# Fused Mamba-2 mixer, MLP, mLSTM-style attention and block-quantised gated FFN

A Trainium2 kernel in raw Bass, and a series of changes to it. Each change is traced through the code, then its result is given.

The printed part of `front` runs a Mamba-2 style block over B = 8 sequences of two 128-step chunks, so T = 16 units n = C * b + c. TensorE's `decays` forms each unit's eight 128 × 128 segment matrices in PSUM banks 0 and 1, four heads to a bank. ScalarE's `exps` turns them into decays in one of four `E` buffers, GpSimd's `mask_scores` zeroes the masked part of `m.scores`, VectorE's `weights` multiplies the two in place, and TensorE's `mix` consumes the product. Each engine runs its own instruction stream, and counting semaphores such as `seg_ps`, `seg_read`, `e_ready`, `g_masked` and `m_ready` order the hand-overs. Later phases compute gates, attention and a quantised feed-forward layer on the same residual.

## The inputs

The reference program's inputs, by name, type and shape:

~~~text
x: float32 [8, 256, 256]
ctx_1024: float32 [8, 256, 256]
L0_attn_in_proj_w: float32 [1160, 256]
L0_attn_conv_w: float32 [640, 4]
L0_attn_conv_b: float32 [640]
L0_attn_dt_bias: float32 [8]
L0_attn_A_log: float32 [8]
L0_attn_D: float32 [8]
L0_attn_ssm_norm_w: float32 [512]
L0_attn_out_proj_w: float32 [256, 512]
L0_attn_rms_w: float32 [256]
L0_attn_fc1_w: float32 [2048, 256]
L0_attn_fc2_w: float32 [256, 1024]
L0_xattn_igate_w: float32 [4, 768]
L0_xattn_igate_b: float32 [4]
L0_xattn_fgate_w: float32 [4, 768]
L0_xattn_fgate_b: float32 [4]
L0_xattn_out_w: float32 [256]
L0_ffn_w_gate: float32 [704, 256]
L0_ffn_w_up: float32 [704, 256]
L0_ffn_w_down: float32 [256, 704]
~~~

## The kernel

This version passes the check below. Parts that the changes do not touch are left out, as marked.

~~~python
from contextlib import ExitStack
import concourse.bass as bass
from concourse import mybir
F32 = mybir.dt.float32
I32 = mybir.dt.int32
BF16 = mybir.dt.bfloat16
ALU = mybir.AluOpType
ACT = mybir.ActivationFunctionType
AX = mybir.AxisListType
P = 128
B, S, D = 8, 256, 256
C = S // P
T = B * C
KD = D // P
DI = 2 * D
NH, HD, NS = 8, 64, 64
CONV = 4
NCH = (DI + 2 * NS) // P
DIN = 2 * DI + 2 * NS + NH
HM = 4 * D
KM = HM // P
XH, XD = 4, 64
FF = 704
KF = -(-FF // P)
GU_ROWS = 2 * FF // P
FFN_W = GU_ROWS * D + KD * FF
QB = 16
LN_EPS = 1e-5
GRID = 1.5 * 2.0 ** 22
SHRINK = 1.0 - 2.0 ** -22
MASKED = -1e30
LEAD = 8
COUNTS = {
# ... lines 34 to 42 left out
def row(buf, i):
    return buf[:, bass.ds(i, 1), :].rearrange("p o c -> p (o c)")
def inner(ap, n):
    return ap.unsqueeze(len(ap.shape)).to_broadcast([*ap.shape, n])
def middle(ap, n):
    return ap.unsqueeze(1).to_broadcast([ap.shape[0], n, ap.shape[1]])
def carry(eng, m):
    eng.sem_inc(m.carried, 1)
def raise_counts(eng, m, phase):
    for count in m.counts[phase].values():
        eng.sem_inc(count, LEAD)
def keep_warm(pe, m, times):
    for _ in range(times):
        pe.transpose(m.bank[0][:, 0:P], m.ident[:], m.ident[:])
def depth_of(stages):
    return max(lag for _, lag in stages)
def step(units, stages, s):
    for stage, lag in stages:
        if 0 <= s - lag < units:
            stage(s - lag, (s - lag) % 2)
# ... lines 63 to 108 left out
def build(nc, a, out):
    ctx = ExitStack()
    with ctx:
        scope = [ctx]
        def sb(name, shape, dt=F32):
            return scope[-1].enter_context(nc.sbuf_tensor(name, shape, dt))
        def plain(names):
            return {n: ctx.enter_context(nc.semaphore(n)) for n in names.split()}
        ps = ctx.enter_context(nc.psum_tensor("ps", [P, 8, 512], F32))
# ... lines 118 to 149 left out
        def together(*parts):
            with ExitStack() as held, nc.Block() as m.block:
                scope.append(held)
                for part in parts:
                    part(m)
                scope.pop()
# ... lines 156 to 166 left out
def softplus_start(dve, done, x, work, sign):
    absx, part = work[0][:], work[4][:]
    dve.scalar_tensor_tensor(absx, x, -1.0, x, ALU.mult, ALU.max).then_inc(done, 1)
    dve.tensor_scalar(part, x, 0.0, None, ALU.max if sign > 0 else ALU.min).then_inc(done, 1)
def softplus_finish(dve, done, exp_done, out, work, sign, before=2):
    e, s2, acc, part = (w[:] for w in work[1:])
    n = before
    def raise_done(ins):
        nonlocal n
        n += 1
        ins.then_inc(done, 1)
    def step(ins):
        raise_done(ins)
        dve.wait_ge(done, n)
# ... lines 181 to 186 left out
    TERMS = 7
# ... lines 188 to 193 left out
class Quantiser:
# ... lines 195 to 203 left out
    STEPS = 9
    STEPS_AWAY = 8
    def step(self, k, unit, x):
# ... lines 207 to 213 left out
        if k > 0 and not (away and k == 6):
            dve.wait_ge(done, base + (k if k <= 5 or not away else k - 1))
        if k == 0:
            dve.tensor_reduce(amax, blocks(x), AX.X, ALU.max, apply_absolute_value=True).then_inc(done, 1)
        elif k == 1:
            dve.tensor_scalar(scale, amax, 1.0 / 6.0, 1e-12, ALU.mult, ALU.max).then_inc(done, 1)
        elif k == 2:
            dve.reciprocal(inv, scale).then_inc(done, 1)
        elif k == 3:
            dve.scalar_tensor_tensor(blocks(v), inner(inv, QB), SHRINK, blocks(x), ALU.mult, ALU.mult).then_inc(done, 1)
# ... lines 224 to 233 left out
        else:
            dve.scalar_tensor_tensor(blocks(x), blocks(v), -1.0, inner(scale, QB), ALU.mult, ALU.mult).then_inc(done, 1)
def masks(pool, m, filled, selected):
    pool.memset(m.ident[:], 0.0)
# ... lines 238 to 245 left out
    def diagonal(t):
        return pool.affine_select(out=t, in_=t, pattern=[[-1, P]], compare_op=ALU.not_equal, fill=1.0,
                                  base=0, channel_multiplier=1)
    def not_after(t, fill):
        return pool.affine_select(out=t, in_=t, pattern=[[1, P]], compare_op=ALU.is_ge, fill=fill,
                                  base=0, channel_multiplier=-1)
# ... lines 252 to 255 left out
    pool.affine_select(out=m.gt[:], in_=m.gt[:], pattern=[[-1, P]], compare_op=ALU.is_gt, fill=0.0,
                       base=0, channel_multiplier=1).then_inc(selected, 1)
def after(eng, count, value):
    if value > 0:
        eng.wait_ge(count, value)
def on(stage, unit, *args, n=B):
    if 0 <= unit < n:
        stage(unit, *args)
def front(m):
    nc, sb, bank = m.nc, m.sb, m.bank
    SCAN, MLP = 9, 18
    STEPS = MLP + B + 3
    PAD = CONV - 1
    TAPPED = 6
    ORDER = [4, 0, 1, 2, 3]
    PAIRS = KM // 2
# ... lines 272 to 286 left out
    E = [[e_conv, e_own[:]], [e_w_in[:, 0, :], e_w_in[:, 1, :]]]
# ... lines 288 to 302 left out
    rstd = sb("ln_rstd", [P, B, C])
    neg_a = sb("neg_a", [P, NH])
    ms = sb("ms", [P, B, C])
    rs = sb("rs", [P, B, C])
# ... lines 307 to 312 left out
    W = T * NH
# ... lines 314 to 318 left out
    both = over_segs("cs", [P, 2, P])
    rest = over_segs("cs_rest", [P, 2, P])
    pieces = over_segs("cs_pieces", [P, 3 * P]).bitcast(BF16).rearrange("p (g k t) -> p g k t", g=2, k=3)
    rows_dram = nc.dram_tensor("segment_rows", (W, 6, P), BF16).ap()
    stationary = segs[:, 0:1024].bitcast(BF16).rearrange("p (r e) -> p r e", r=2)
    moving = segs[:, 1024:2048].bitcast(BF16).rearrange("p (r e) -> p r e", r=2)
    FLOOR, ON_GRID = -200.0, 1.5 * 2.0 ** 15
    ROWS_IN = 4 * 16
    over_z = carver(m.zs[:].rearrange("p t e -> p (t e)"))
    over_x = carver(m.xs[:].rearrange("p t e -> p (t e)"))
    w_fc2 = over_z("w_fc2", [P, KM, D])
    m.ffn_w = over_z("ffn_w", [P, FFN_W])
    gate = over_x("gate", [P, 2, 2 * S])
    hid = over_x("hid", [P, 2, KM, S])
    q = over_x("q", [P, C, D])
    kT = over_x("kT", [P, 2, KD, S])
    UNIT = FFN_W // B
    s = m.plain(
        "tap_ready filled selected pads_clear w_in_in taps_in later_in "
        "ln_stats ln_mv ln_ve ln_rstd u_ready u_ps uT_ready dt_ps sp_dve sp_act sp_exp da_ready da_ps cs_step "
        "pieces_ready segs_kept segs_set seg_stored decays_kept xbc_ps xpad_ready conv_step conv_ready silu_ready "
        "xsT_ps xs_saved z_ps z_saved g_ps g_saved g_masked e_ready "
        "seg_ps seg_read m_ready dtx_ready edtx_ready y_ps dx_ready off_ready y_off y_sum yg_ready ms_ready ms_mean "
        "rs_ready ygT_ps ygT_ready o_ps u2_ready ms2_ready ms2_mean rs2_ready xn_ready xnT_ps xnT_ready "
        "weights_scaled weights_summed")
    x_in = [m.plain(f"x_in{b}")[f"x_in{b}"] for b in range(B)]
    rows_in = [m.plain(f"rows_in{r}")[f"rows_in{r}"] for r in range(2)]
    g = m.plain(
        "wq_step x_u k_in0 k_in1 fc1_ps gate_ready hid_ready fc2_ps x1_ready q_stats q_mv_ready q_ve_ready "
        "q_rstd_ready q_ready qT_ps qT_ready gates_ps gates_saved ffn_w_in fc2_in")
    k_in = (g["k_in0"], g["k_in1"])
    wq = Quantiser(nc.vector, g["wq_step"], "wq", over_z, UNIT, lead=0)
    TAPS = [(m.conv_w, "conv_w"), (m.conv_b, "conv_b"), (m.head_c, "head_c")]
    LATER = [(m.norm_w, "norm_w"), (m.rms_w, "rms_w"), (m.w_out, "w_out"), (m.gate_w, "gate_w"),
             (m.gate_b, "gate_b"), (m.out_w, "out_w"), (m.w_fc1, "w_fc1")]
    block = m.block
    @block.sync
    def _(sp):
        src = m.a["x"].rearrange("(t p) d -> p t d", p=P)
        for b in range(B):
            here = slice(C * b, C * (b + 1))
            sp.dma_start(m.x_res[:, here, :], src[:, here, :]).then_inc(x_in[b], 16)
            if b == 1:
# ... lines 362 to 370 left out
        for n in range(T):
            r = n % 2
            after(sp, s["seg_ps"], 2 * (n - 1))
            for half in range(2):
                src = rows_dram[n * NH:(n + 1) * NH, 3 * half:3 * half + 3, :].rearrange("h k t -> k h t")
                to = 6 * half
                sp.dma_start(moving[to:to + 3, r, :].rearrange("k (h t) -> k h t", h=NH), src)\
                  .then_inc(rows_in[r], 16)
                sp.dma_start(stationary[to + 3:to + 6, r, :].rearrange("k (h t) -> k h t", h=NH), src)\
                  .then_inc(rows_in[r], 16)
        sp.wait_ge(s["ygT_ps"], T)
        sp.wait_ge(s["ms_ready"], T)
        sp.dma_start(w_fc2, m.a["w_fc2"]).then_inc(g["fc2_in"], 16)
        sp.dma_start(m.ffn_w, m.a["ffn_w"]).then_inc(g["ffn_w_in"], 16)
        for b in range(B):
            after(sp, g["gates_ps"], b - 1)
            sp.dma_start(kT[:, b % 2, :, :], m.a["ctxT"][:, :, b * S:(b + 1) * S]).then_inc(k_in[b % 2], 16)
    @block.gpsimd
    def _(pool):
        pool.memset(ones, 1.0)
        masks(pool, m, s["filled"], s["selected"])
        def rstds(b):
            pool.wait_ge(s["ln_mv"], b + 1)
            pool.tensor_scalar(ve[:, b, :], mv[:, b, :, 1], LN_EPS, None, ALU.add).then_inc(s["ln_ve"], 1)
            pool.wait_ge(s["ln_ve"], b + 1)
            pool.tensor_tensor(rstd[:, b, :], ve[:, b, :], m.minus_half[:, 0:C], ALU.pow).then_inc(s["ln_rstd"], 1)
        def sum_weights():
            pool.wait_ge(s["later_in"], 16 * len(LATER))
            pool.tensor_tensor(m.gate_kv[:], m.gate_w[:, KD:2 * KD, :], m.gate_w[:, 2 * KD:, :], ALU.add)\
                .then_inc(s["weights_summed"], 1)
        def mask_scores(b):
            pool.wait_ge(s["g_saved"], b + 1)
            for block in (0, 2):
                tile = m.scores[:, b, block * P:(block + 1) * P]
                last = pool.affine_select(out=tile, in_=tile, pattern=[[1, P]], compare_op=ALU.is_ge, fill=0.0,
                                          base=0, channel_multiplier=-1)
            last.then_inc(s["g_masked"], 1)
        def skips(b):
            for c in range(C):
                n = C * b + c
                pool.wait_ge(s["xs_saved"], n + 1)
                pool.wait_ge(s["g_ps"], B)
                after(pool, s["yg_ready"], n - 1)
                pool.tensor_tensor(heads(dx[:, c, :]), heads(m.xs[:, n, :]), inner(m.head_c[:, 2, :], HD), ALU.mult)\
                    .then_inc(s["dx_ready"], 1)
        def norm_gate(b):
            pool.wait_ge(s["ms_ready"], C * (b + 1))
            pool.tensor_scalar(ms[:, b, :], ms[:, b, :], 1.0 / DI, LN_EPS, ALU.mult, ALU.add).then_inc(s["ms_mean"], 1)
            pool.wait_ge(s["ms_mean"], b + 1)
            pool.tensor_tensor(rs[:, b, :], ms[:, b, :], m.minus_half[:, 0:C], ALU.pow).then_inc(s["rs_ready"], 1)
        def norm_sum(b):
            pool.wait_ge(s["ms2_ready"], C * (b + 1))
            pool.tensor_scalar(ms2[:, b, :], ms2[:, b, :], 1.0 / D, LN_EPS, ALU.mult, ALU.add)\
                .then_inc(s["ms2_mean"], 1)
            pool.wait_ge(s["ms2_mean"], b + 1)
            pool.tensor_tensor(rs2[:, b, :], ms2[:, b, :], m.minus_half[:, 0:C], ALU.pow).then_inc(s["rs2_ready"], 1)
        def q_rstds(b):
            pool.wait_ge(g["q_mv_ready"], b + 1)
            pool.tensor_scalar(q_ve[:, b, :], q_mv[:, b, :, 1], LN_EPS, None, ALU.add).then_inc(g["q_ve_ready"], 1)
            pool.wait_ge(g["q_ve_ready"], b + 1)
            pool.tensor_tensor(q_rstd[:, b, :], q_ve[:, b, :], m.minus_half[:, 0:C], ALU.pow)\
                .then_inc(g["q_rstd_ready"], 1)
        def add_mamba(b):
            pool.wait_ge(s["u2_ready"], b + 1)
            here = slice(C * b, C * (b + 1))
            pool.tensor_tensor(m.x_res[:, here, :], m.x_res[:, here, :], m.u_res[:, here, :], ALU.add)\
                .then_inc(g["x_u"], 1)
        for k in range(STEPS):
            on(rstds, 2 * k)
            on(rstds, 2 * k + 1)
            if k == 4:
                sum_weights()
            on(mask_scores, k - 3)
            on(skips, k - SCAN - 1)
            on(norm_gate, k - SCAN - 2)
            on(norm_sum, k - SCAN - 4)
            on(add_mamba, k - MLP)
            on(q_rstds, k - MLP - 1)
    @block.tensor
    def _(pe):
        def turn_u(b):
            pe.wait_ge(s["u_ready"], b + 1)
            after(pe, s["uT_ready"], b)
            for kk in range(KD):
                for c in range(C):
                    last = pe.transpose(bank[0][:, kk * S + c * P:kk * S + (c + 1) * P],
                                        m.u_res[:, C * b + c, kk * P:(kk + 1) * P], m.ident[:])
            last.then_inc(s["u_ps"], 1)
        def turned_u(b, kk):
            return m.xnT[:, b, kk * S:(kk + 1) * S]
        def time_steps(j):
            pe.wait_ge(s["w_in_in"], 16 * KD)
            pe.wait_ge(s["uT_ready"], 2 * j + 2)
            for n in range(4 * j, 4 * j + 4):
                for kk in range(KD):
                    last = pe.matmul(bank[7][:, n * NH:(n + 1) * NH],
                                     turned_u(n // C, kk)[:, (n % C) * P:(n % C + 1) * P],
                                     w_in[:, kk, DIN - NH:DIN], start=(kk == 0), stop=(kk == KD - 1))
            last.then_inc(s["dt_ps"], 1)
        def sum_steps():
            pe.wait_ge(s["da_ready"], 1)
            pe.wait_ge(s["selected"], 2)
            pe.matmul(bank[7][:, P:2 * P], m.gt[:], flat(m.da[:]), start=True, stop=True)
            pe.matmul(bank[7][:, 2 * P:3 * P], m.le[:], flat(m.da[:]), start=True, stop=True)
            pe.transpose(bank[7][:, 3 * P:4 * P], flat(m.da[:]), m.ident[:]).then_inc(s["da_ps"], 1)
        def channels(b, tiles):
# ... lines 477 to 486 left out
        def rows(b, c):
            after(pe, s["z_saved"], C * b + c - 1)
            for kk in range(KD):
                last = pe.matmul(bank[3 + c][:], turned_u(b, kk)[:, c * P:(c + 1) * P], w_in[:, kk, 0:DI],
                                 start=(kk == 0), stop=(kk == KD - 1))
            last.then_inc(s["z_ps"], 1)
        def score(b):
            pe.wait_ge(s["silu_ready"], NCH * b + 1)
            after(pe, s["g_saved"], b)
            p = b % 2
            pe.matmul(bank[6][:, 0:S], bF[:, p, 0:P], cF[:, p, :], start=True, stop=True)
            pe.matmul(bank[6][:, S:S + P], bF[:, p, P:S], cF[:, p, P:S], start=True,
                      stop=True).then_inc(s["g_ps"], 1)
        def turn_x(b, c):
            pe.wait_ge(s["silu_ready"], NCH * b + NCH)
            after(pe, s["xs_saved"], C * b + c)
            for k in range(DI // P):
                last = pe.transpose(bank[5][:, k * P:(k + 1) * P], xF[:, b % 2, k, c * P:(c + 1) * P], m.ident[:])
            last.then_inc(s["xsT_ps"], 1)
        def decays(b, c):
            n = C * b + c
            r = n % 2
            pe.wait_ge(rows_in[r], ROWS_IN * (n // 2 + 1))
            pe.wait_ge(s["xpad_ready"], NCH * B)
            pe.wait_ge(s["selected"], 2)
            for half in range(2):
                after(pe, s["seg_read"], 2 * n + half - 1)
                for h in range(4):
                    cols = slice((4 * half + h) * P, (4 * half + h + 1) * P)
                    last = pe.matmul(bank[half][:, h * P:(h + 1) * P], stationary[:, r, cols], moving[:, r, cols],
                                     start=True, stop=True)
                last.then_inc(s["seg_ps"], 1)
        def mix(b, c):
            n, p = C * b + c, b % 2
            pe.wait_ge(s["m_ready"], n + 1)
            pe.wait_ge(s["dtx_ready"], b + 1)
            if c == 1:
                pe.wait_ge(s["z_saved"], T)
            after(pe, s["y_sum"], n - 1)
            for h in range(NH):
                last = pe.matmul(bank[2 + c][:, h * HD:(h + 1) * HD], E[p][c][:, h * P:(h + 1) * P],
                                 dtx[:, p, c, h * HD:(h + 1) * HD], start=True, stop=True)
            if c == 1:
                pe.wait_ge(s["edtx_ready"], b + 1)
                after(pe, s["off_ready"], b)
                last = pe.matmul(bank[4][:], m.scores[:, b, P:2 * P], edtx[:, p, :], start=True, stop=True)
            last.then_inc(s["y_ps"], 1)
        def turn(b, c):
            n = C * b + c
            pe.wait_ge(s["yg_ready"], n + 1)
            pe.wait_ge(s["xs_saved"], T)
            after(pe, s["ygT_ready"], n)
            for k in range(DI // P):
                last = pe.transpose(bank[5][:, k * P:(k + 1) * P], m.zs[:, n, k * P:(k + 1) * P], m.ident[:])
            last.then_inc(s["ygT_ps"], 1)
        def project_out(b, c):
            pe.wait_ge(s["weights_scaled"], 1)
            pe.wait_ge(s["g_saved"], B)
            pe.wait_ge(s["ygT_ready"], C * b + c + 1)
            after(pe, s["u2_ready"], b)
# ... lines 547 to 559 left out
        def fc1(b, pair):
            n, r = PAIRS * b + pair, pair % 2
            pe.wait_ge(s["xnT_ready"], b + 1)
            pe.wait_ge(s["later_in"], 16 * len(LATER))
            pe.wait_ge(s["seg_read"], 2 * T)
            pe.wait_ge(s["y_sum"], T - 1 + r)
            after(pe, g["hid_ready"], n - 1)
# ... lines 567 to 653 left out
    def _(act):
        for dst, name in TAPS:
            act.dma_start(dst[:], m.a[name]).then_inc(s["taps_in"], 16)
        act.wait_ge(s["taps_in"], 16 * len(TAPS))
        act.activation(neg_a[:], m.head_c[:, 1, :], ACT.Exp).then_inc(s["sp_exp"], 1)
        act.wait_ge(s["pads_clear"], 1)
        def turned(b):
            act.wait_ge(s["u_ps"], b + 1)
            act.activation(m.xnT[:, b, :], bank[0][:], ACT.Copy).then_inc(s["uT_ready"], 1)
        def step_exp():
            act.wait_ge(s["sp_dve"], 1)
            act.activation(work[1], work[0], ACT.Exp, scale=-1.0).then_inc(s["sp_act"], 1)
        def pad(b, k):
            n = NCH * b + k
            act.wait_ge(s["xbc_ps"], n + 1)
            after(act, s["conv_ready"], NCH * (b - 1))
            act.activation(xpad[:, b % 2, k, PAD:], bank[1 + n % 2][:, 0:S], ACT.Copy).then_inc(s["xpad_ready"], 1)
        def first_tap(b, k):
            n, ch = NCH * b + k, ORDER[k]
            act.wait_ge(s["xpad_ready"], n + 1)
            act.wait_ge(s["silu_ready"], NCH * (b - 1))
            act.activation(conv[:, b % 2, k, :], xpad[:, b % 2, k, 0:S], ACT.Copy, scale=m.conv_w[:, ch, 0:1])\
               .then_inc(s["tap_ready"], 1)
        def silu(b, k):
            p, ch = b % 2, ORDER[k]
            act.wait_ge(s["conv_ready"], NCH * b + k + 1)
            if k == 0:
                after(act, s["g_ps"], b - 1)
                act.activation(bF[:, p, :], conv[0:NS, p, k, :], ACT.Silu, bias=m.conv_b[0:NS, ch:ch + 1])
                act.activation(cF[:, p, :], conv[NS:P, p, k, :], ACT.Silu,
                               bias=m.conv_b[NS:P, ch:ch + 1]).then_inc(s["silu_ready"], 1)
            else:
                if k == 1:
                    after(act, s["xsT_ps"], C * (b - 1))
                act.activation(xF[:, p, ch, :], conv[:, p, k, :], ACT.Silu,
                               bias=m.conv_b[:, ch:ch + 1]).then_inc(s["silu_ready"], 1)
        def scale_weights():
            act.wait_ge(s["later_in"], 16 * len(LATER))
            for k in range(DI // P):
                last = act.activation(m.w_out[:, k, :], m.w_out[:, k, :], ACT.Copy, scale=m.norm_w[:, k:k + 1])
            last.then_inc(s["weights_scaled"], 1)
        def save_scores(b):
            act.wait_ge(s["g_ps"], b + 1)
            act.activation(m.scores[:, b, :], bank[6][:, 0:3 * P], ACT.Copy).then_inc(s["g_saved"], 1)
        def silu_z(b, c):
            act.wait_ge(s["z_ps"], C * b + c + 1)
            act.activation(m.zs[:, C * b + c, :], bank[3 + c][:], ACT.Silu).then_inc(s["z_saved"], 1)
        def save_x(b, c):
            act.wait_ge(s["xsT_ps"], C * b + c + 1)
            act.activation(m.xs[:, C * b + c, :], bank[5][:], ACT.Copy).then_inc(s["xs_saved"], 1)
        def ends():
            act.wait_ge(s["da_ps"], 1)
            act.wait_ge(s["pieces_ready"], 1)
            act.activation(flat(m.decay_to_end[:]), bank[7][:, P:2 * P], ACT.Exp)
            act.activation(flat(m.decay_from_start[:]), bank[7][:, 2 * P:3 * P], ACT.Exp)\
               .then_inc(s["decays_kept"], 1)
        def exps(b, c):
            n = C * b + c
            if b == 1:
                act.wait_ge(s["z_ps"], T)
            after(act, s["y_ps"], n - 3)
            for half in range(2):
                act.wait_ge(s["seg_ps"], 2 * n + half + 1)
                act.activation(E[b % 2][c][:, 512 * half:512 * (half + 1)], bank[half][:], ACT.Relu, scale=-1.0)\
                   .then_inc(s["seg_read"], 1)
            act.wait_ge(s["seg_read"], 2 * (n + 1))
            act.activation(E[b % 2][c], E[b % 2][c], ACT.Exp, scale=-1.0).then_inc(s["e_ready"], 1)
        def squares(b, c):
            n = C * b + c
            act.wait_ge(s["yg_ready"], n + 1)
            act.wait_ge(s["xsT_ps"], T)
            after(act, s["o_ps"], n - 1)
            act.activation(ygT[:, c, :], m.zs[:, n, :], ACT.Square, accum_out=ms[:, b, c:c + 1])\
               .then_inc(s["ms_ready"], 1)
        def turned_y(b, c):
            n = C * b + c
            act.wait_ge(s["ygT_ps"], n + 1)
            act.wait_ge(s["ms_ready"], n + 1)
            act.activation(ygT[:, c, :], bank[5][:], ACT.Copy).then_inc(s["ygT_ready"], 1)
        def squares2(b):
            act.wait_ge(s["u2_ready"], b + 1)
            for c in range(C):
                n = C * b + c
                after(act, s["ms2_ready"], n)
                act.activation(junk2, m.u_res[:, n, :], ACT.Square,
                               accum_out=ms2[:, b, c:c + 1]).then_inc(s["ms2_ready"], 1)
        def normed(b):
            act.wait_ge(s["rs2_ready"], b + 1)
            after(act, s["xnT_ps"], b)
            for c in range(C):
                last = act.activation(xn[:, c, :], m.u_res[:, C * b + c, :], ACT.Copy, scale=rs2[:, b, c:c + 1])
            last.then_inc(s["xn_ready"], 1)
        def turned_xn(b):
            act.wait_ge(s["xnT_ps"], b + 1)
            for kk in range(KD):
                cols = slice(kk * S, (kk + 1) * S)
                last = act.activation(m.xnT[:, b, cols], bank[7][:, cols], ACT.Copy, scale=m.rms_w[:, kk:kk + 1])
            last.then_inc(s["xnT_ready"], 1)
        def silu_gate(b, pair):
            n, r = PAIRS * b + pair, pair % 2
            act.wait_ge(s["yg_ready"], T)
            act.wait_ge(g["fc1_ps"], n + 1)
            after(act, g["hid_ready"], n - 1)
            act.activation(gate[:, r, :], bank[2 + r][:], ACT.Silu).then_inc(g["gate_ready"], 1)
        def turned_q(b):
            act.wait_ge(g["qT_ps"], b + 1)
            act.activation(m.xnT[:, b, :], bank[6][:], ACT.Copy).then_inc(g["qT_ready"], 1)
        for k in range(STEPS):
# ... lines 762 to 765 left out
            for i in range(3):
                on(pad, k - 2, i)
                on(first_tap, k - 2 if k - 2 >= TAPPED else B, i)
                on(silu, k - 3, i)
            on(turned, 2 * k - 2)
# ... lines 771 to 798 left out
    def _(dve):
# ... lines 800 to 809 left out
        def apply(b):
            dve.wait_ge(s["ln_rstd"], b + 1)
            for c in range(C):
                last = dve.tensor_scalar(m.u_res[:, C * b + c, :], m.x_res[:, C * b + c, :], mv[:, b, c, 0:1],
                                         rstd[:, b, c:c + 1], ALU.subtract, ALU.mult)
            last.then_inc(s["u_ready"], 1)
        def convolve(b, tiles):
# ... lines 817 to 819 left out
            for tap in range(CONV):
                for k in tiles:
# ... lines 822 to 838 left out
                    dve.scalar_tensor_tensor(conv[:, p, k, :], xpad[:, p, k, tap:tap + S],
                                             m.conv_w[:, ch, tap:tap + 1], conv[:, p, k, :], ALU.mult, ALU.add)\
                       .then_inc(s["conv_step"] if tap < PAD else s["conv_ready"], 1)
        def soft_start():
            dve.wait_ge(s["dt_ps"], 4)
            dve.tensor_tensor(raw.rearrange("p (t h) -> p t h", h=NH),
                              bank[7][:, 0:W].rearrange("p (t h) -> p t h", h=NH),
                              middle(m.head_c[:, 0, :], T), ALU.add).then_inc(s["cs_step"], 1)
            dve.wait_ge(s["cs_step"], 1)
            softplus_start(dve, s["sp_dve"], raw, work, 1.0)
        def soft_rest():
            n = softplus_finish(dve, s["sp_dve"], s["sp_act"], flat(m.dt[:]), work, 1.0)
            dve.wait_ge(s["sp_exp"], 1)
            dve.tensor_scalar(neg_a[:], neg_a[:], -1.0, None, ALU.mult).then_inc(s["sp_dve"], 1)
            dve.wait_ge(s["sp_dve"], n + 1)
            dve.tensor_tensor(m.da[:], m.dt[:], middle(neg_a[:], T), ALU.mult).then_inc(s["da_ready"], 1)
        def pieces_of_sums():
            at = 1
            def step(ins):
                nonlocal at
                at += 1
                ins.then_inc(s["cs_step"], 1)
                dve.wait_ge(s["cs_step"], at)
# ... lines 862 to 875 left out
        def set_segs():
            dve.wait_ge(s["seg_stored"], 16)
            dve.memset(stationary, 0.0)
            dve.memset(moving, -1.0).then_inc(s["segs_kept"], 1)
            dve.wait_ge(s["segs_kept"], 1)
            dve.memset(stationary[0:12, :, :], 1.0).then_inc(s["segs_set"], 1)
        def inputs(b):
            p = b % 2
            dve.wait_ge(s["xs_saved"], C * (b + 1))
            dve.wait_ge(s["xsT_ps"], C * (B - 1))
            dve.wait_ge(s["conv_ready"], NCH * B)
            after(dve, s["y_ps"], C * (b - 1))
            for c in range(C):
                last = dve.tensor_tensor(heads(dtx[:, p, c, :]), heads(m.xs[:, C * b + c, :]),
                                         inner(m.dt[:, C * b + c, :], HD), ALU.mult)
            last.then_inc(s["dtx_ready"], 1)
            dve.wait_ge(s["dtx_ready"], b + 1)
            dve.wait_ge(s["decays_kept"], 1)
            after(dve, s["yg_ready"], C * (b - 1))
            dve.tensor_tensor(heads(edtx[:, p, :]), heads(dtx[:, p, 0, :]),
                              inner(m.decay_to_end[:, C * b, :], HD), ALU.mult).then_inc(s["edtx_ready"], 1)
        def weights(b, c):
            n = C * b + c
            dve.wait_ge(s["e_ready"], n + 1)
            dve.wait_ge(s["g_masked"], b + 1)
            kept = m.scores[:, b, 0:P] if c == 0 else m.scores[:, b, 2 * P:3 * P]
            e = heads(E[b % 2][c])
            dve.tensor_tensor(e, e, middle(kept, NH), ALU.mult).then_inc(s["m_ready"], 1)
        def outputs(b, c):
            n, p = C * b + c, b % 2
            dve.wait_ge(s["y_ps"], n + 1)
            dve.wait_ge(s["dx_ready"], n + 1)
            y = dx[:, c, :]
            if c == 1:
                carried = edtx[:, p, :]
                dve.tensor_tensor(heads(carried), heads(bank[4][:]), inner(m.decay_from_start[:, n, :], HD), ALU.mult)\
                   .then_inc(s["off_ready"], 1)
                dve.wait_ge(s["off_ready"], b + 1)
                dve.tensor_tensor(y, y, carried, ALU.add).then_inc(s["y_off"], 1)
                dve.wait_ge(s["y_off"], b + 1)
            dve.tensor_tensor(y, bank[2 + c][:], y, ALU.add).then_inc(s["y_sum"], 1)
            dve.wait_ge(s["y_sum"], n + 1)
            dve.wait_ge(s["z_saved"], n + 1)
            dve.tensor_tensor(m.zs[:, n, :], y, m.zs[:, n, :], ALU.mult).then_inc(s["yg_ready"], 1)
        def sums(b):
            dve.wait_ge(s["rs_ready"], b + 1)
            dve.wait_ge(s["o_ps"], C * (b + 1))
            for c in range(C):
                here = m.u_res[:, C * b + c, :]
# ... lines 925 to 949 left out
        def gate_rows(b):
            dve.wait_ge(g["gates_ps"], b + 1)
            dve.tensor_tensor(m.graw[:, C * b:C * (b + 1), :],
                              bank[7][:, 0:C * 2 * XH].rearrange("p (c g) -> p c g", c=C),
                              middle(m.gate_b[:], C), ALU.add).then_inc(g["gates_saved"], 1)
        def norm(b):
            dve.wait_ge(g["q_rstd_ready"], b + 1)
# ... lines 957 to 961 left out
        def quantise(b, first, end):
            if first == 0:
                dve.wait_ge(g["ffn_w_in"], 16)
                after(dve, g["wq_step"], Quantiser.STEPS * b)
            for k in range(first, end):
                wq.step(k, b, m.ffn_w[:, b * UNIT:(b + 1) * UNIT])
# ... lines 968 to 1001 left out
def gates(m):
    nc, sb, bank = m.nc, m.sb, m.bank
    ROWS = B * XH
    m.rows_dram = nc.dram_tensor("running_max", (ROWS, 3, S), BF16).ap()
# ... lines 1006 to 1027 left out
    BETWEEN = 6
# ... lines 1029 to 1032 left out
    def _(pool):
        pool.memset(m.w_dn[FF - (KF - 1) * P:, KF - 1, :], 0.0).then_inc(s["gt_ones"], 1)
        pool.wait_ge(s["gt_ones"], 1)
        pool.memset(ones[:], 1.0).then_inc(s["gt_ones"], 1)
# ... lines 1037 to 1046 left out
        def step(ins):
            nonlocal n
            n += 1
            ins.then_inc(s["gt_dve"], 1)
            dve.wait_ge(s["gt_dve"], n)
# ... lines 1052 to 1072 left out
    def _(act):
        act.wait_ge(s["gt_dve"], 2)
        act.activation(work[1][:], work[0][:], ACT.Exp, scale=-1.0).then_inc(s["gt_act"], 1)
        def save(n):
            dst = groups[n][1]
            act.wait_ge(s["w_turned"], n + 1)
            act.activation(dst, bank[4 + n % 4][0:dst.shape[0], 0:dst.shape[1]], ACT.Copy).then_inc(s["w_saved"], 1)
        for n in range(BETWEEN):
            save(n)
        act.wait_ge(s["gt_dve"], m.nm_at)
        act.activation(nm[:], nm[:], ACT.Exp, scale=-1.0).then_inc(s["gt_act"], 1)
        act.wait_ge(s["gt_dve"], m.parts_at)
        act.dma_start(m.rows_dram, parts[:]).then_inc(m.max_stored, 16)
# ... lines 1086 to 1095 left out
        def turn(n):
            if n >= 4:
                pe.wait_ge(s["w_saved"], n - 3)
            for k, src in enumerate(groups[n][0]):
                last = pe.transpose(bank[4 + n % 4][0:src.shape[1], k * P:(k + 1) * P], src, m.ident[:])
            last.then_inc(s["w_turned"], 1)
# ... lines 1102 to 1112 left out
def mixer_and_ffn(m):
# ... lines 1114 to 1131 left out
    BEGIN, OVERLAP = B - 1, 5
    v_in = (s["v_in0"], s["v_in1"])
    t = m.plain("ones_set pads_zero")
    def both(ap):
        return ap.rearrange("p (c h) -> p c h", c=C)
    HALF = FF // 2
# ... lines 1138 to 1156 left out
        def load_r(b, p):
            sp.wait_ge(m.max_stored, 16)
            sp.wait_ge(s["arg1_ps"], LEAD + b - 1)
            carry(sp, m)
            sp.dma_start(rmax[0:3, p, :].rearrange("j (h t) -> j h t", h=XH),
                         m.rows_dram[bass.ds(b * XH, XH), :, :].rearrange("h j t -> j h t")).then_inc(r_in[p], 16)
        def load_qk(b, p):
            sp.wait_ge(s["qk_ps"], LEAD + C * (b - 1))
            carry(sp, m)
            sp.dma_start(kT[:, p, :, :], m.a["ctxT"][:, :, bass.ds(b * S, S)]).then_inc(arrived[p], 16)
            sp.dma_start(qT[:, p, :, :].rearrange("p k t -> p (k t)"), row(m.xnT, b)).then_inc(arrived[p], 16)
# ... lines 1168 to 1182 left out
        def store(t, p):
            sp.wait_ge(f["y_ready"], LEAD + t + 1)
            sp.dma_start(m.out[bass.ds(t, 1), :, :].rearrange("o p d -> (o p) d"), y[:, p, :])\
              .then_inc(y_out[p], 16)
# ... lines 1187 to 1190 left out
    def _(pe):
        def args(b, p):
# ... lines 1193 to 1207 left out
            pe.matmul(bank[2][:].rearrange("p (h t) -> p h t", h=XH), m.ident_h[:], middle(m.masked_h[:], XH),
                      start=False, stop=True, skip_group_check=True).then_inc(s["arg1_ps"], 1)
        def scores(b, p, c, par):
            width = S - c * P
            lanes = slice(XD * par, XD * par + XD)
# ... lines 1213 to 1217 left out
        def scores0(b, p):
            pe.wait_ge(s["w_ready"], LEAD + C * (b - 1) + 1)
            scores(b, p, 0, 0)
            scores(b, p, 0, 1).then_inc(s["qk_ps"], 1)
        def scores1_even(b, p):
            pe.wait_ge(m.w_saved, m.w_saves)
            pe.wait_ge(arrived[p], LEAD + 2 * (8 * b + (16 - 8 * p)))
            pe.wait_ge(s["w_ready"], LEAD + C * b)
            scores(b, p, 1, 0).then_inc(s["half_ps"], 1)
        def scores1_odd(b, p):
            pe.wait_ge(s["half_ps"], LEAD + b + 1)
            scores(b, p, 1, 1).then_inc(s["qk_ps"], 1)
        def sums(b, p):
            pe.wait_ge(s["w_ready"], LEAD + C * (b + 1))
# ... lines 1232 to 1279 left out
    def _(act):
# ... lines 1281 to 1294 left out
        def squares(b, p):
            act.wait_ge(s["c_ready"], LEAD + b + 1)
            act.wait_ge(s["v_ready"], LEAD + b)
            act.activation(sq[:].rearrange("p g e -> p (g e)"), h[:, p, :, :].rearrange("p g e -> p (g e)"),
                           ACT.Square).then_inc(s["sq_ready"], 1)
# ... lines 1300 to 1305 left out
        def silu(t, p):
            act.wait_ge(f["gu_ps"], LEAD + t + 1)
            act.wait_ge(f["h_prod"], LEAD + t)
            act.activation(sg[:].rearrange("p (j n) -> p j n", j=2), ps[:, 1:3, 0:HALF], ACT.Silu)\
               .then_inc(f["sg_ready"], 1)
        def turned_x(t, p):
            act.wait_ge(f["xT_ps"], LEAD + t + 1)
            act.wait_ge(f["gu_ps"], LEAD + t - 1)
            act.activation(xT[:, p, :], bank[0][:, 0:KD * P], ACT.Copy).then_inc(f["xT_ready"], 1)
        def lift_h(t, p):
            act.wait_ge(f["hq_step"], LEAD + Quantiser.STEPS_AWAY * t + 5)
            act.activation(hq.g[:], hq.g[:], ACT.Relu, bias=m.grid_bias[:], scale=GRID).then_inc(f["h_lifted"], 1)
        def lift_x(t, p):
            act.wait_ge(f["xq_step"], LEAD + Quantiser.STEPS_AWAY * t + 5)
            act.activation(xq.g[:], xq.g[:], ACT.Relu, bias=m.grid_bias[:], scale=GRID).then_inc(f["x_lifted"], 1)
        def norm(t, p):
            act.wait_ge(f["f_shift_ready"], LEAD + t + 1)
            act.wait_ge(f["xT_ps"], LEAD + t - 1)
            act.activation(xf[:, p, :], row(m.x_res, t), ACT.Identity, bias=shift[:, p, :], scale=rstd[:, p, :])\
               .then_inc(f["xf_norm"], 1)
# ... lines 1326 to 1329 left out
    def _(dve):
        def weights(b, p, c):
            n = C * b + c
            w, done = ((w0, s["w0_exp"]), (w1, s["w1_exp"]))[c]
            dve.wait_ge(s["qk_ps"], LEAD + n + 1)
            dve.wait_ge(done, LEAD + b + 1)
            for k in range(2 if c == 0 else 1):
                mine = (w[:, p, 2 * k:2 * k + 2, :] if c == 0 else w[:, p, :, :]).rearrange("p k t -> p (k t)")
                last = dve.scalar_tensor_tensor(mine, bank[3 + k if c == 0 else 5][:], XD ** -0.5, mine, ALU.mult,
                                                ALU.mult)
            last.then_inc(s["w_ready"], 1)
        def normalise(b, p):
# ... lines 1342 to 1346 left out
            STEPS = 5
            base = LEAD + STEPS * b
            dve.tensor_scalar(d, sums[:, :, :, XD], -1.0, None, ALU.mult).then_inc(s["post"], 1)
            dve.wait_ge(s["post"], base + 1)
            dve.tensor_tensor(d, sums[:, :, :, XD], d, ALU.max).then_inc(s["post"], 1)
            dve.wait_ge(s["post"], base + 2)
            nm = m.nm_tok[:].rearrange("p (c r) -> p c r", c=C)[:, :, bass.ds(b * XH, XH)]
            dve.scalar_tensor_tensor(d, d, 1e-8, nm, ALU.add, ALU.max).then_inc(s["post"], 1)
            dve.wait_ge(s["post"], base + 3)
            dve.reciprocal(den[:, p, :], den[:, p, :]).then_inc(s["post"], 1)
            dve.wait_ge(s["post"], base + 4)
            hp = h[:, p, :, :]
            for c in range(C):
# ... lines 1360 to 1363 left out
            dve.tensor_reduce(mu[:], hp, AX.X, ALU.add).then_inc(s["post"], 1)
            dve.wait_ge(s["post"], base + 5)
            dve.scalar_tensor_tensor(hp, inner(mu[:], XD), -1.0 / XD, hp, ALU.mult, ALU.add).then_inc(s["c_ready"], 1)
        def variance(b, p):
            dve.wait_ge(s["sq_ready"], LEAD + b + 1)
            dve.wait_ge(s["v_rstd"], LEAD + b - 1)
            dve.tensor_reduce(var[:, p, :], sq[:], AX.X, ALU.add).then_inc(s["v_ready"], 1)
        def scale(b, p):
            dve.wait_ge(s["v_rstd"], LEAD + b + 1)
            hp = h[:, p, :, :]
            dve.tensor_tensor(hp, hp, inner(rv[:, p, :], XD), ALU.mult).then_inc(s["hn_ready"], 1)
        def tile_stats(t, p):
            dve.wait_ge(s["x2_ready"], LEAD + t + C - p)
            carry(dve, m)
            dve.bn_stats(st[:, p, :], row(m.x_res, t)).then_inc(f["f_stats"], 1)
        def tile_mean(t, p):
            dve.wait_ge(f["f_stats"], LEAD + t + 1)
            carry(dve, m)
            dve.bn_aggr(mv[:, p, :], st[:, p, :]).then_inc(f["f_mv_ready"], 1)
        def product(t, p):
            dve.wait_ge(f["sg_ready"], LEAD + t + 1)
            dve.wait_ge(f["hT_ps"], LEAD + t - 1)
            dve.tensor_tensor(hf[:, p, 0:FF].rearrange("p (j n) -> p j n", j=2), ps[:, 3:5, 0:HALF],
                              sg[:].rearrange("p (j n) -> p j n", j=2), ALU.mult).then_inc(f["h_prod"], 1)
        def step_x(k):
            def stage(t, p):
                if k == 0:
                    dve.wait_ge(f["xf_norm"], LEAD + t + 1)
                    dve.wait_ge(f["xq_step"], LEAD + Quantiser.STEPS_AWAY * t)
                xq.step(k, t, xf[:, p, :])
            return stage
        def step_h(k):
            def stage(t, p):
                if k == 0:
                    dve.wait_ge(f["h_prod"], LEAD + t + 1)
                    dve.wait_ge(f["hq_step"], LEAD + Quantiser.STEPS_AWAY * t)
                hq.step(k, t, hf[:, p, 0:FF])
            return stage
        def output(t, p):
            dve.wait_ge(f["dn_ps"], LEAD + t + 1)
            dve.wait_ge(y_out[p], LEAD + 8 * t - 8 * p)
            dve.tensor_tensor(y[:, p, :], row(m.x_res, t), bank[7][:, 0:D], ALU.add).then_inc(f["y_ready"], 1)
# ... lines 1406 to 1412 left out
    def _(pool):
# ... lines 1414 to 1420 left out
        def residual(b, p):
            pool.wait_ge(s["hn_ready"], LEAD + b + 1)
            rows = h[:, p, :, :].rearrange("p (c h) e -> p c (h e)", c=C)
            pool.tensor_tensor(rows, rows, middle(m.out_w[:], C), ALU.mult).then_inc(s["hn_scaled"], 1)
            pool.wait_ge(s["hn_scaled"], LEAD + b + 1)
            here = m.x_res[:, bass.ds(C * b, C), :]
# ... lines 1427 to 1444 left out
def kernel(**inputs):
# ... lines 1446 to 1449 left out
    def columns(w):
        n, k = w.shape
        kt = -(-k // P)
        full = np.zeros((kt * P, n), w.dtype)
        full[:k] = w.T
        return full.reshape(kt, P, n).transpose(1, 0, 2)
    def tiles(v):
        return v.reshape(-1, P, *v.shape[1:]).swapaxes(0, 1)
    def spread(v):
        return np.broadcast_to(v, (P, *v.shape))
# ... lines 1460 to 1481 left out
    aps = {k[3:]: nc.dram_tensor(k, v.shape, mybir.dt.from_np(v.dtype), kind="ExternalInput").ap()
           for k, v in arrays.items()}
    out = nc.dram_tensor("out", (T, P, D), F32, kind="ExternalOutput").ap()
# ... lines 1485 to 1488 left out
~~~

## The check

Each version is built for the chip and then run in the instruction-level simulator with its race detector on. The run must end, and the outputs must be finite and agree with the reference within bounds. A version can fail by a data race (a PSUM bank conflict among them), a semaphore race, a deadlock, NaN or inf, wrong values, a read of memory that it has not written, or a refusal by the build. The simulator fills memory that was never written with NaN and refuses most reads of bytes that still belong to an earlier tile.

## Change 1, to the kernel above

~~~diff
--- before.py
+++ after.py
@@ -337,7 +337,7 @@
         "tap_ready filled selected pads_clear w_in_in taps_in later_in "
         "ln_stats ln_mv ln_ve ln_rstd u_ready u_ps uT_ready dt_ps sp_dve sp_act sp_exp da_ready da_ps cs_step "
         "pieces_ready segs_kept segs_set seg_stored decays_kept xbc_ps xpad_ready conv_step conv_ready silu_ready "
-        "xsT_ps xs_saved z_ps z_saved g_ps g_saved g_masked e_ready "
+        "xsT_ps xs_saved z_ps z_saved g_ps g_saved "
         "seg_ps seg_read m_ready dtx_ready edtx_ready y_ps dx_ready off_ready y_off y_sum yg_ready ms_ready ms_mean "
         "rs_ready ygT_ps ygT_ready o_ps u2_ready ms2_ready ms2_mean rs2_ready xn_ready xnT_ps xnT_ready "
         "weights_scaled weights_summed")
@@ -398,13 +398,6 @@
             pool.wait_ge(s["later_in"], 16 * len(LATER))
             pool.tensor_tensor(m.gate_kv[:], m.gate_w[:, KD:2 * KD, :], m.gate_w[:, 2 * KD:, :], ALU.add)\
                 .then_inc(s["weights_summed"], 1)
-        def mask_scores(b):
-            pool.wait_ge(s["g_saved"], b + 1)
-            for block in (0, 2):
-                tile = m.scores[:, b, block * P:(block + 1) * P]
-                last = pool.affine_select(out=tile, in_=tile, pattern=[[1, P]], compare_op=ALU.is_ge, fill=0.0,
-                                          base=0, channel_multiplier=-1)
-            last.then_inc(s["g_masked"], 1)
         def skips(b):
             for c in range(C):
                 n = C * b + c
@@ -440,7 +433,6 @@
             on(rstds, 2 * k + 1)
             if k == 4:
                 sum_weights()
-            on(mask_scores, k - 3)
             on(skips, k - SCAN - 1)
             on(norm_gate, k - SCAN - 2)
             on(norm_sum, k - SCAN - 4)
@@ -511,10 +503,12 @@
             pe.wait_ge(s["selected"], 2)
             for half in range(2):
                 after(pe, s["seg_read"], 2 * n + half - 1)
+                pe.matmul(heads4(bank[half]), m.ident_h[:], middle(m.masked_h[:], 4), start=True, stop=False,
+                          skip_group_check=True)
                 for h in range(4):
                     cols = slice((4 * half + h) * P, (4 * half + h + 1) * P)
                     last = pe.matmul(bank[half][:, h * P:(h + 1) * P], stationary[:, r, cols], moving[:, r, cols],
-                                     start=True, stop=True)
+                                     start=False, stop=(h == 3), skip_group_check=True)
                 last.then_inc(s["seg_ps"], 1)
         def mix(b, c):
             n, p = C * b + c, b % 2
@@ -714,10 +708,8 @@
             after(act, s["y_ps"], n - 3)
             for half in range(2):
                 act.wait_ge(s["seg_ps"], 2 * n + half + 1)
-                act.activation(E[b % 2][c][:, 512 * half:512 * (half + 1)], bank[half][:], ACT.Relu, scale=-1.0)\
+                act.activation(E[b % 2][c][:, 512 * half:512 * (half + 1)], bank[half][:], ACT.Exp)\
                    .then_inc(s["seg_read"], 1)
-            act.wait_ge(s["seg_read"], 2 * (n + 1))
-            act.activation(E[b % 2][c], E[b % 2][c], ACT.Exp, scale=-1.0).then_inc(s["e_ready"], 1)
         def squares(b, c):
             n = C * b + c
             act.wait_ge(s["yg_ready"], n + 1)
@@ -896,11 +888,11 @@
                               inner(m.decay_to_end[:, C * b, :], HD), ALU.mult).then_inc(s["edtx_ready"], 1)
         def weights(b, c):
             n = C * b + c
-            dve.wait_ge(s["e_ready"], n + 1)
-            dve.wait_ge(s["g_masked"], b + 1)
-            kept = m.scores[:, b, 0:P] if c == 0 else m.scores[:, b, 2 * P:3 * P]
+            dve.wait_ge(s["seg_read"], 2 * (n + 1))
+            dve.wait_ge(s["g_saved"], b + 1)
+            mask = m.scores[:, b, 0:P] if c == 0 else m.scores[:, b, 2 * P:3 * P]
             e = heads(E[b % 2][c])
-            dve.tensor_tensor(e, e, middle(kept, NH), ALU.mult).then_inc(s["m_ready"], 1)
+            dve.tensor_tensor(e, e, middle(mask, NH), ALU.mult).then_inc(s["m_ready"], 1)
         def outputs(b, c):
             n, p = C * b + c, b % 2
             dve.wait_ge(s["y_ps"], n + 1)
~~~

The change replaces the GpSimd masking of `m.scores` with a matmul that puts `m.masked_h` into `bank[half]` ahead of the segment products, and has `exps` apply one `Exp` straight from PSUM. Two things are to be checked: whether the four `start=False` matmuls in `decays` add onto the mask in every column, and whether `seg_read` and `g_saved` order every write to `E` and `m.scores` before `weights` reads them.

Each half of `decays` opens with `m.ident_h` times `middle(m.masked_h[:], 4)`, `start=True`, over 4 × 128 = 512 fp32 columns, one whole bank. By the Trainium skill's PSUM page, this clears the bank's written bits, overwrites, and sets the bits of the columns written. The four products follow with `start=False` at `h * P:(h + 1) * P`, columns 0 to 511. TensorE matmuls complete in program order, so each product meets set bits and adds. The next `n` clears again, behind `after(pe, s["seg_read"], 2 * n + half - 1)`, the count of that bank's previous read. Where the mask holds `MASKED = -1e30`, `Exp` gives 0.

`exps` writes `E[b % 2][c]` in two activations whose completions raise `seg_read` to 2n + 1 and 2n + 2; no in-place pass follows them. `weights` waits for 2(n + 1), so both halves have landed. `save_scores` writes `m.scores[:, b, :]` and raises `g_saved` to b + 1, the value awaited. The scores are unmasked but finite, so the zeros in `E` keep masked positions at 0.

Verdict: it passes the check.

Result: the version passed the check.

## Change 2, to the kernel above

~~~diff
--- before.py
+++ after.py
@@ -896,7 +896,7 @@
                               inner(m.decay_to_end[:, C * b, :], HD), ALU.mult).then_inc(s["edtx_ready"], 1)
         def weights(b, c):
             n = C * b + c
-            dve.wait_ge(s["e_ready"], n + 1)
+            dve.wait_ge(s["seg_read"], 2 * (n + 1))
             dve.wait_ge(s["g_masked"], b + 1)
             kept = m.scores[:, b, 0:P] if c == 0 else m.scores[:, b, 2 * P:3 * P]
             e = heads(E[b % 2][c])
~~~

The change makes `weights` wait for `seg_read` at `2 * (n + 1)` where it waited for `e_ready` at `n + 1`. Two things are to be checked: whether `g_masked` still orders the masking of `m.scores` before `kept` is read, and whether `seg_read` at that count means that the last ScalarE write to `E[b % 2][c]` has completed.

`mask_scores(b)` waits for `g_saved` at b + 1, masks blocks 0 and 2 on GpSimd, and puts its `g_masked` increment on the second `affine_select`. Each Q7 core finishes its share of the first before starting the second, so a count of b + 1 covers both blocks. `weights` still waits for that value, and `kept` is ordered.

`E[b % 2][c]` is written three times on ScalarE for each n. The two `Relu` activations carry `seg_read` to 2n + 1 and 2n + 2. ScalarE itself then waits for `seg_read` at 2 * (n + 1), and only after that does the in-place `Exp` rewrite all 1024 columns, raising `e_ready`.

With n = 0, `seg_read` reaches 2 when the second `Relu` completes. That one event releases both the `Exp` on ScalarE and, once `g_masked` is 1, the `tensor_tensor` on VectorE. Both read and write `E[0][0]`. The `Exp` increments only `e_ready`, which no printed line awaits any more. VectorE's read of `E` is therefore unordered with the `Exp` write: it can take rectified segments instead of decays, on a chip as well.

Verdict: it fails with a data race.

Result: the version failed with a data race.

~~~text
RaceCondition: Single-core race (core 0)
READ(fold) without proper synchronization with prior op WRITE(fold) which is Activation instruction #149, but this READ is only synchronized with Activation instructions through #148.
Prior Instruction I-2684 : ACT Activation wait:S[seg_read]>=2 out=[dt.float32@fold_set:[[4880, 128], [1, 1024]]] in=[dt.float32@fold_set:[[4880, 128], [1, 1024]], 0, -1, 0] func=ActivationFunctionType.Exp  update:S[e_ready]++1
Current Instruction I-3657 : DVE TensorTensor wait:S[g_masked]>=1 out=[dt.float32@fold_set:[[4880, 128], [1, 1024]]] in=[dt.float32@fold_set:[[4880, 128], [1, 1024]], dt.float32@scores_set:[[3072, 128], [0, 8], [1, 128]]] op=AluOpType.mult  update:S[m_ready]++1
~~~

## Change 3, on top of change 1

~~~diff
--- before.py
+++ after.py
@@ -508,7 +508,7 @@
                 for h in range(4):
                     cols = slice((4 * half + h) * P, (4 * half + h + 1) * P)
                     last = pe.matmul(bank[half][:, h * P:(h + 1) * P], stationary[:, r, cols], moving[:, r, cols],
-                                     start=False, stop=(h == 3), skip_group_check=True)
+                                     start=True, stop=True)
                 last.then_inc(s["seg_ps"], 1)
         def mix(b, c):
             n, p = C * b + c, b % 2
~~~

The change gives each of the four per-head matmuls in `decays` `start=True, stop=True`, where they followed the `m.masked_h` matmul with `start=False`. Two things are to be checked: whether `bank[half]` still holds the sum of mask and segment products when `exps` reads it, and whether the product that `weights` forms from `E` and `m.scores` is finite and zero at every masked position.

The `m.masked_h` matmul writes all 512 columns of `bank[half]`. Each product behind it now has `start=True`, which by the Trainium skill's PSUM page clears the bank's bits and overwrites the columns addressed. Heads 0 to 3 address columns 0 to 511, and TensorE matmuls complete in program order. When `seg_ps` rises, every mask entry has been replaced and the bank holds segment products alone.

`set_segs` and the row DMAs pair ones with `moving` pieces and -1.0 with `stationary` pieces, so a product is the column's sum minus the partition's. `m.da` is a softplus times a negated exponential, never positive. At a masked position, column before partition, the difference is therefore a sum of up to 127 steps, none of them negative. `exps` applies `ACT.Exp` to it uncapped. An fp32 exponential overflows above 88.7, reached by 127 steps of 0.7 or by a single step of a fast-decaying head; `FLOOR` beside these buffers is -200.0.

The first inf arises in that `Exp` of `bank[half]`, before `weights` runs. `m.scores` comes unmasked from `save_scores`, so the product would not be zero there either.

Verdict: it produces NaN or inf.

Result: the version produced NaN or inf.

~~~text
NonfiniteError: dt.float32@ps_set:[[4096, 128], [1, 512]]_acted has 8128 nonfinite elements, 12.40234375%
~~~
